# Filler matmuls on the tensor engine in the attention pass and the two plain aggregation passes, with a wider zero tile that feeds them

A Trainium2 kernel in raw Bass, reviewed for correctness before it was run.

## The reference

~~~python
import numpy as np
import jax
import jax.numpy as jnp
def _softmax(x, axis=-1):
    return jax.nn.softmax(x, axis=axis)
def _gelu(x):
    return jax.nn.gelu(x, approximate=True)
def _silu(x):
    return jax.nn.silu(x)
def _sigmoid(x):
    return jax.nn.sigmoid(x)
def _layernorm(x, axis=-1, eps=1e-05):
    m = jnp.mean(x, axis=axis, keepdims=True)
    v = jnp.var(x, axis=axis, keepdims=True)
    return (x - m) / jnp.sqrt(v + eps)
def _scatter_add(tgt, idx, src, axis=0):
    return tgt.at[idx].add(src)
def _segment_sum(src, seg, n):
    return jax.ops.segment_sum(src, seg, n)
kernel_name = 'mk_gnn_resnorm_d4_gnn_r8_40c523'
def setup_inputs(seed: int=0):
    np.random.seed(seed)
    _w = jnp.asarray
    def _rec_inputs():
        import jax
        import jax.numpy as jnp
        _gk = jax.random.key(seed)
        x = -0.0001006 + 1 * jax.random.normal(jax.random.fold_in(_gk, 1), (6250, 96), jnp.float32)
        _s = jax.random.randint(jax.random.fold_in(_gk, 2), (50000,), 0, 6250, jnp.int32)
        _d = jax.random.randint(jax.random.fold_in(_gk, 3), (50000,), 0, 6250, jnp.int32)
        _loop = jnp.arange(6250, dtype=jnp.int32)
        src = jnp.concatenate([_s, _d, _loop])
        dst = jnp.concatenate([_d, _s, _loop])
        _o = jnp.argsort(dst, stable=True)
        src = src[_o]
        dst = dst[_o]
        edge_attr_96 = 5.93493e-05 + 1.00006 * jax.random.normal(jax.random.fold_in(_gk, 12), (106250, 96), jnp.float32)
        edge_weight = jax.random.uniform(jax.random.fold_in(_gk, 14), (106250,), jnp.float32, 0.0, 0.999998)
        return (x, src, dst, edge_attr_96, edge_weight)
    x, src, dst, edge_attr_96, edge_weight = _rec_inputs()
    def _L0_gnn_setup():
        import jax, jax.numpy as jnp
        import numpy as np
        N_NODES = 6250
        N_EDGES = 100000
        IN_DIM = 96
        NUM_HEADS = 8
        HEAD_DIM = IN_DIM // NUM_HEADS
        key = jax.random.key(seed)
        ks = jax.random.split(key, 11)
        s = 1.0 / np.sqrt(IN_DIM)
        return {'x': jax.random.normal(ks[0], (N_NODES, IN_DIM), dtype=jnp.float32), 'edge_index': jax.random.randint(ks[1], (2, N_EDGES), 0, N_NODES, dtype=jnp.int64), 'edge_attr': jax.random.normal(ks[2], (N_EDGES, IN_DIM), dtype=jnp.float32), 'Wq': jax.random.normal(ks[3], (IN_DIM, IN_DIM), dtype=jnp.float32) * s, 'bq': jax.random.normal(ks[4], (IN_DIM,), dtype=jnp.float32) * s, 'Wk': jax.random.normal(ks[5], (IN_DIM, IN_DIM), dtype=jnp.float32) * s, 'bk': jax.random.normal(ks[6], (IN_DIM,), dtype=jnp.float32) * s, 'We': jax.random.normal(ks[7], (IN_DIM, IN_DIM), dtype=jnp.float32) * s, 'be': jax.random.normal(ks[8], (IN_DIM,), dtype=jnp.float32) * s, 'Wv': jax.random.normal(ks[9], (IN_DIM, IN_DIM), dtype=jnp.float32) * s, 'bv': jax.random.normal(ks[10], (IN_DIM,), dtype=jnp.float32) * s}
    _L0_gnn_all = _L0_gnn_setup()
    _L0_gnn_in = {k: v for k, v in _L0_gnn_all.items() if k in ('Wq', 'bq', 'Wk', 'bk', 'We', 'be', 'Wv', 'bv')}
    del _L0_gnn_all
    def _L1_gnn_setup():
        import jax, jax.numpy as jnp
        import numpy as np
        N_NODES = 12500
        N_EDGES = 100000
        D = 96
        BN_EPS = 1e-05
        LEAKY_SLOPE = 0.01
        def _batch_norm(h, gamma, beta):
            mu = h.mean(axis=0)
            var = jnp.mean(jnp.square(h - mu), axis=0)
            return gamma * (h - mu) * jax.lax.rsqrt(var + BN_EPS) + beta
        def _forward(x, edge_index, W_self1, W_neigh1, W_pool, b_pool, W_self2, W_neigh2, g1, beta1, g2, beta2):
            src, dst = (edge_index[0], edge_index[1])
            n = x.shape[0]
            deg = jax.ops.segment_sum(jnp.ones((src.shape[0],), x.dtype), dst, num_segments=n)
            agg_sum = jax.ops.segment_sum(x[src], dst, num_segments=n)
            h_mean = agg_sum / jnp.maximum(deg, 1.0)[:, None]
            out1 = x @ W_self1 + h_mean @ W_neigh1
            out1 = _batch_norm(out1, g1, beta1)
            hp = jax.nn.relu(x @ W_pool + b_pool)
            agg_max = jax.ops.segment_max(hp[src], dst, num_segments=n)
            h_max = jnp.where(deg[:, None] > 0, agg_max, 0.0)
            out2 = x @ W_self2 + h_max @ W_neigh2
            out2 = _batch_norm(out2, g2, beta2)
            return jax.nn.leaky_relu(out1 + out2, negative_slope=LEAKY_SLOPE)
        key = jax.random.key(seed)
        ks = jax.random.split(key, 9)
        x = jax.random.normal(ks[0], (N_NODES, D), dtype=jnp.float32)
        edge_index = jax.random.randint(ks[1], (2, N_EDGES), 0, N_NODES, dtype=jnp.int64)
        s = 0.05
        return {'x': x, 'edge_index': edge_index, 'W_self1': jax.random.normal(ks[2], (D, D), dtype=jnp.float32) * s, 'W_neigh1': jax.random.normal(ks[3], (D, D), dtype=jnp.float32) * s, 'W_pool': jax.random.normal(ks[4], (D, D), dtype=jnp.float32) * s, 'b_pool': jax.random.normal(ks[5], (D,), dtype=jnp.float32) * s, 'W_self2': jax.random.normal(ks[6], (D, D), dtype=jnp.float32) * s, 'W_neigh2': jax.random.normal(ks[7], (D, D), dtype=jnp.float32) * s, 'g1': jnp.ones((D,), jnp.float32), 'beta1': jnp.zeros((D,), jnp.float32), 'g2': jnp.ones((D,), jnp.float32), 'beta2': jnp.zeros((D,), jnp.float32)}
    _L1_gnn_all = _L1_gnn_setup()
    _L1_gnn_in = {k: v for k, v in _L1_gnn_all.items() if k in ('W_self1', 'W_neigh1', 'W_pool', 'b_pool', 'W_self2', 'W_neigh2', 'g1', 'beta1', 'g2', 'beta2')}
    del _L1_gnn_all
    def _L2_gnn_setup():
        import jax, jax.numpy as jnp
        import numpy as np
        N_NODES = 6250
        N_EDGES = 100000
        D_IN = 96
        D_OUT = 96
        key = jax.random.key(seed)
        k1, k2, k3, k4 = jax.random.split(key, 4)
        feat = jax.random.normal(k1, (N_NODES, D_IN), dtype=jnp.float32)
        std = (2.0 / (D_IN + D_OUT)) ** 0.5
        weight = jax.random.normal(k2, (D_IN, D_OUT), dtype=jnp.float32) * std
        bias = jnp.zeros((D_OUT,), dtype=jnp.float32)
        src = jax.random.randint(k3, (N_EDGES,), 0, N_NODES, dtype=jnp.int64)
        dst = jax.random.randint(k4, (N_EDGES,), 0, N_NODES, dtype=jnp.int64)
        return {'feat': feat, 'weight': weight, 'bias': bias, 'src': src, 'dst': dst}
    _L2_gnn_all = _L2_gnn_setup()
    _L2_gnn_in = {k: v for k, v in _L2_gnn_all.items() if k in ('weight', 'bias')}
    del _L2_gnn_all
    def _L3_gnn_setup():
        import jax, jax.numpy as jnp
        import numpy as np
        LN_EPS = 1e-05
        N_NODES = 6250
        N_EDGES = 100000
        IN_DIM = 96
        OUT_DIM = 96
        key = jax.random.key(seed)
        k = jax.random.split(key, 5)
        x = jax.random.normal(k[0], (N_NODES, IN_DIM), dtype=jnp.float32)
        edge_index = jax.random.randint(k[1], (2, N_EDGES), 0, N_NODES, dtype=jnp.int64 if jax.config.read('jax_enable_x64') else jnp.int32)
        edge_weight = jax.random.uniform(k[2], (N_EDGES,), dtype=jnp.float32)
        W = jax.random.normal(k[3], (IN_DIM, OUT_DIM), dtype=jnp.float32) / np.sqrt(IN_DIM)
        bias = jnp.zeros((OUT_DIM,), dtype=jnp.float32)
        gamma = jnp.ones((OUT_DIM,), dtype=jnp.float32)
        beta = jnp.zeros((OUT_DIM,), dtype=jnp.float32)
        return {'x': x, 'edge_index': edge_index, 'edge_weight': edge_weight, 'W': W, 'bias': bias, 'gamma': gamma, 'beta': beta}
    _L3_gnn_all = _L3_gnn_setup()
    _L3_gnn_in = {k: v for k, v in _L3_gnn_all.items() if k in ('W', 'bias', 'gamma', 'beta')}
    del _L3_gnn_all
    return {'x': x, 'src': src, 'dst': dst, 'edge_attr_96': edge_attr_96, 'edge_weight': edge_weight, 'L0_gnn_Wq': _L0_gnn_in['Wq'], 'L0_gnn_bq': _L0_gnn_in['bq'], 'L0_gnn_Wk': _L0_gnn_in['Wk'], 'L0_gnn_bk': _L0_gnn_in['bk'], 'L0_gnn_We': _L0_gnn_in['We'], 'L0_gnn_be': _L0_gnn_in['be'], 'L0_gnn_Wv': _L0_gnn_in['Wv'], 'L0_gnn_bv': _L0_gnn_in['bv'], 'L1_gnn_W_self1': _L1_gnn_in['W_self1'], 'L1_gnn_W_neigh1': _L1_gnn_in['W_neigh1'], 'L1_gnn_W_pool': _L1_gnn_in['W_pool'], 'L1_gnn_b_pool': _L1_gnn_in['b_pool'], 'L1_gnn_W_self2': _L1_gnn_in['W_self2'], 'L1_gnn_W_neigh2': _L1_gnn_in['W_neigh2'], 'L1_gnn_g1': _L1_gnn_in['g1'], 'L1_gnn_beta1': _L1_gnn_in['beta1'], 'L1_gnn_g2': _L1_gnn_in['g2'], 'L1_gnn_beta2': _L1_gnn_in['beta2'], 'L2_gnn_weight': _L2_gnn_in['weight'], 'L2_gnn_bias': _L2_gnn_in['bias'], 'L3_gnn_W': _L3_gnn_in['W'], 'L3_gnn_bias': _L3_gnn_in['bias'], 'L3_gnn_gamma': _L3_gnn_in['gamma'], 'L3_gnn_beta': _L3_gnn_in['beta']}
def reference(x, src, dst, edge_attr_96, edge_weight, L0_gnn_Wq, L0_gnn_bq, L0_gnn_Wk, L0_gnn_bk, L0_gnn_We, L0_gnn_be, L0_gnn_Wv, L0_gnn_bv, L1_gnn_W_self1, L1_gnn_W_neigh1, L1_gnn_W_pool, L1_gnn_b_pool, L1_gnn_W_self2, L1_gnn_W_neigh2, L1_gnn_g1, L1_gnn_beta1, L1_gnn_g2, L1_gnn_beta2, L2_gnn_weight, L2_gnn_bias, L3_gnn_W, L3_gnn_bias, L3_gnn_gamma, L3_gnn_beta):
    import jax
    import jax.numpy as jnp
    def _L0_gnn_ref(x, edge_index, edge_attr, Wq, bq, Wk, bk, We, be, Wv, bv):
        import jax, jax.numpy as jnp
        import numpy as np
        N_NODES = 6250
        N_EDGES = 100000
        IN_DIM = 96
        NUM_HEADS = 8
        HEAD_DIM = IN_DIM // NUM_HEADS
        N = x.shape[0]
        H, D = (NUM_HEADS, HEAD_DIM)
        Q_h = (x @ Wq + bq).reshape(N, H, D)
        K_h = (x @ Wk + bk).reshape(N, H, D)
        V_h = (x @ Wv + bv).reshape(N, H, D)
        E = (edge_attr @ We + be).reshape(-1, H, D)
        src_idx = edge_index[0]
        dst_idx = edge_index[1]
        src = K_h[src_idx]
        dest = Q_h[dst_idx]
        score = src * dest / jnp.sqrt(jnp.asarray(D, x.dtype))
        score = score * E
        score = jnp.exp(jnp.clip(score.sum(-1, keepdims=True), -5.0, 5.0))
        msg = V_h[src_idx] * score
        wV = jax.ops.segment_sum(msg, dst_idx, num_segments=N)
        Z = jax.ops.segment_sum(score, dst_idx, num_segments=N)
        h_out = wV / (Z + 1e-06)
        return h_out.reshape(N, H * D)
    def _L1_gnn_ref(x, edge_index, W_self1, W_neigh1, W_pool, b_pool, W_self2, W_neigh2, g1, beta1, g2, beta2):
        import jax, jax.numpy as jnp
        import numpy as np
        N_NODES = 12500
        N_EDGES = 100000
        D = 96
        BN_EPS = 1e-05
        LEAKY_SLOPE = 0.01
        def _batch_norm(h, gamma, beta):
            mu = h.mean(axis=0)
            var = jnp.mean(jnp.square(h - mu), axis=0)
            return gamma * (h - mu) * jax.lax.rsqrt(var + BN_EPS) + beta
        def _forward(x, edge_index, W_self1, W_neigh1, W_pool, b_pool, W_self2, W_neigh2, g1, beta1, g2, beta2):
            src, dst = (edge_index[0], edge_index[1])
            n = x.shape[0]
            deg = jax.ops.segment_sum(jnp.ones((src.shape[0],), x.dtype), dst, num_segments=n)
            agg_sum = jax.ops.segment_sum(x[src], dst, num_segments=n)
            h_mean = agg_sum / jnp.maximum(deg, 1.0)[:, None]
            out1 = x @ W_self1 + h_mean @ W_neigh1
            out1 = _batch_norm(out1, g1, beta1)
            hp = jax.nn.relu(x @ W_pool + b_pool)
            agg_max = jax.ops.segment_max(hp[src], dst, num_segments=n)
            h_max = jnp.where(deg[:, None] > 0, agg_max, 0.0)
            out2 = x @ W_self2 + h_max @ W_neigh2
            out2 = _batch_norm(out2, g2, beta2)
            return jax.nn.leaky_relu(out1 + out2, negative_slope=LEAKY_SLOPE)
        return _forward(x, edge_index, W_self1, W_neigh1, W_pool, b_pool, W_self2, W_neigh2, g1, beta1, g2, beta2)
    def _L2_gnn_ref(feat, weight, bias, src, dst):
        import jax, jax.numpy as jnp
        import numpy as np
        N_NODES = 6250
        N_EDGES = 100000
        D_IN = 96
        D_OUT = 96
        N = feat.shape[0]
        ones = jnp.ones(src.shape[0], dtype=feat.dtype)
        out_deg = jax.ops.segment_sum(ones, src, num_segments=N)
        in_deg = jax.ops.segment_sum(ones, dst, num_segments=N)
        ci = jnp.clip(out_deg, 1.0, None) ** (-0.5)
        cj = jnp.clip(in_deg, 1.0, None) ** (-0.5)
        msg = feat[src] * ci[src, None]
        agg = jax.ops.segment_sum(msg, dst, num_segments=N) * cj[:, None]
        h = jnp.where(in_deg[:, None] > 0, agg, feat)
        return jnp.matmul(h, weight) + bias
    def _L3_gnn_ref(x, edge_index, edge_weight, W, bias, gamma, beta):
        import jax, jax.numpy as jnp
        import numpy as np
        LN_EPS = 1e-05
        N_NODES = 6250
        N_EDGES = 100000
        IN_DIM = 96
        OUT_DIM = 96
        h = x @ W
        src, dst = (edge_index[0], edge_index[1])
        msgs = h[src] * edge_weight[:, None]
        agg = jax.ops.segment_sum(msgs, dst, num_segments=x.shape[0])
        y = agg + bias
        mu = jnp.mean(y, axis=-1, keepdims=True)
        var = jnp.mean(jnp.square(y - mu), axis=-1, keepdims=True)
        y = (y - mu) * jax.lax.rsqrt(var + LN_EPS)
        return y * gamma + beta
    edge_index = jnp.stack([src, dst])
    x = _layernorm(x + _L0_gnn_ref(x, edge_index, edge_attr_96, L0_gnn_Wq, L0_gnn_bq, L0_gnn_Wk, L0_gnn_bk, L0_gnn_We, L0_gnn_be, L0_gnn_Wv, L0_gnn_bv), axis=-1)
    x = _layernorm(x + _L1_gnn_ref(x, edge_index, L1_gnn_W_self1, L1_gnn_W_neigh1, L1_gnn_W_pool, L1_gnn_b_pool, L1_gnn_W_self2, L1_gnn_W_neigh2, L1_gnn_g1, L1_gnn_beta1, L1_gnn_g2, L1_gnn_beta2), axis=-1)
    x = _layernorm(x + _L2_gnn_ref(x, L2_gnn_weight, L2_gnn_bias, src, dst), axis=-1)
    x = _layernorm(x + _L3_gnn_ref(x, edge_index, edge_weight, L3_gnn_W, L3_gnn_bias, L3_gnn_gamma, L3_gnn_beta), axis=-1)
    return x
_drawn_inputs = setup_inputs
def setup_inputs(seed=0):
    import zlib
    import numpy as np
    out = dict(_drawn_inputs(seed))
    spreads = {'L1_gnn_g1': (1.0, 0.2),
     'L1_gnn_beta1': (0.0, 0.1),
     'L1_gnn_g2': (1.0, 0.2),
     'L1_gnn_beta2': (0.0, 0.1),
     'L2_gnn_bias': (0.0, 0.1),
     'L3_gnn_bias': (0.0, 0.349),
     'L3_gnn_gamma': (1.0, 0.2),
     'L3_gnn_beta': (0.0, 0.1)}
    factors = {'L1_gnn_b_pool': 24.0}
    for name, (base, spread) in spreads.items():
        noise = np.random.default_rng([zlib.crc32(name.encode()), seed]).standard_normal(out[name].shape)
        drawn = base * np.exp(spread * noise) if base else spread * noise
        out[name] = jnp.asarray(drawn.astype(out[name].dtype))
    for name, factor in factors.items():
        out[name] = (out[name] * factor).astype(out[name].dtype)
    return out
~~~

## The kernel before

This version passed the check below.

Parts that the change does not touch are left out, as marked.

~~~python
from contextlib import ExitStack
import concourse.bass as bass
from concourse import mybir
P = 128
TQ = 4
QE = TQ * P
GQ = 4
GP = GQ // 2
GT = GQ * TQ
CT = 5
CN = CT * P
CB = 2
HEADS = 8
RJ = 8
PARTS = 3
LN_EPS = 1e-5
BN_EPS = 1e-5
BN_DIM = 6
ALU = mybir.AluOpType
ACT = mybir.ActivationFunctionType
F32 = mybir.dt.float32
BF16 = mybir.dt.bfloat16
I32 = mybir.dt.int32
AX_X = mybir.AxisListType.X
def node_tiles(n):
    body = CT * CB * P
    return -(-(n + P) // body) * CT * CB
def edge_tiles(e):
    return -(-e // (P * GT)) * GT
class Signal:
    def __init__(self, sem, base):
        self.sem, self.base = sem, base
def wait(eng, signal, value):
    if not isinstance(value, int) or value > 0:
        eng.wait_ge(signal.sem, value + signal.base)
def groups(eng, body, n):
    body(0, n == 1)
    if n > 2:
        with eng.Fori(1, n - 1) as i:
            body(i, False)
    if n > 1:
        body(n - 1, True)
def staged(eng, front, back, n):
    def body(i, last):
        for b in range(CB):
            c = i * CB + b
            front(c, b, i)
            if not isinstance(c, int) or c > 0:
                back(c - 1, (b - 1) % CB, i if b else i - 1)
    groups(eng, body, n)
    back(n * CB - 1, CB - 1, n - 1)
class Steps:
    def __init__(self, eng, signal, base, pin):
        self.eng, self.sem, self.base, self.n, self.pin = eng, signal.sem, base + signal.base, 0, pin
    def did(self, ins):
        ins.then_inc(self.sem, 1)
        self.n += 1
    def settle(self, pinned=False):
        self.eng.wait_ge(self.sem, self.base + self.n)
        if pinned:
            self.eng.sem_inc(self.pin, 1)
def gnn_kernel(nc, N, E, dims, a):
    F = dims["F"]
    NT, ET = node_tiles(N), edge_tiles(E)
    NP, EP = NT * P, ET * P
    NQ, NG = ET // TQ, ET // GT
    NCH, NB = NT // CT, NT // CT // CB
    RP = ET // RJ
    D = F // HEADS
    KV, AGG, PAIR = 2 * F, F + HEADS, 2 * F
    HALF = CN // 2
    assert RP <= P and F % 32 == 0 and F + 1 <= P and NG >= 3 and NB >= 3 and N + P <= NP
    ctx = ExitStack()
    with ctx:
        def sb(name, shape, dt=F32):
            return ctx.enter_context(nc.sbuf_tensor(name, shape, dt))
        def sem(name):
            return ctx.enter_context(nc.semaphore(name))
        def dram(name, shape, dt=F32):
            return nc.dram_tensor(name, shape, dt, kind="Internal").ap()
        kv_table = dram("kv_table", (NP, KV))
        q_table = dram("q_table", (NP, PARTS * F), BF16)
        pair_table = dram("pair_table", (NP, PAIR))
        ci_table = dram("ci_table", (NP, F))
        h_table = dram("h_table", (NP, F))
        sums = [dram(f"sums{n}", (EP, w)) for n, w in enumerate((AGG, PAIR, F, F))]
        rank_rows = dram("rank_rows", (NQ, QE), BF16)
        keep_rows = dram("keep_rows", (NQ, QE), BF16)
        carry_rows = dram("carry_rows", (NQ, QE))
        ident = sb("ident", [P, P])
        iota_row = sb("iota_row", [P, P], BF16)
        zeros = sb("zeros", [P, P], BF16)
        upto = sb("upto", [P, P])
        ones = sb("ones", [P, P])
        iota_col = sb("iota_col", [P, 1])
        x_nodes = sb("x_nodes", [P, NT, F])
        rank_col = sb("rank_col", [P, ET])
        weight_col = sb("weight_col", [P, ET])
        src_lo = sb("src_lo", [P, ET])
        src_hi = sb("src_hi", [P, ET])
        dst_lo = sb("dst_lo", [P, ET])
        dst_hi = sb("dst_hi", [P, ET])
        starts = sb("starts", [1, ET], I32)
        wide = sb("wide", [P, 2, NP])
        w_qkv = sb("w_qkv", [F + 1, 3 * F])
        w_e = sb("w_e", [F + 1, F])
        w_pool = sb("w_pool", [F + 1, F])
        w_s1 = sb("w_s1", [F, F])
        w_s2 = sb("w_s2", [F, F])
        w_n1 = sb("w_n1", [F, F])
        w_n2 = sb("w_n2", [F, F])
        w_2 = sb("w_2", [F + 1, F])
        w_3 = sb("w_3", [F, F])
        bn_par = sb("bn_par", [F, 4])
        row_par = sb("row_par", [P, 3, F])
        src_idx = sb("src_idx", [P, GQ, TQ], I32)
        rows = sb("rows", [P, GQ, TQ, KV])
        attr = sb("attr", [F + 1, GQ, QE])
        rank_row = sb("rank_row", [P, GQ, QE], BF16)
        keep_row = sb("keep_row", [F, GQ, QE], BF16)
        carry = sb("carry", [P, GQ, QE])
        q_win = sb("q_win", [P, GQ, TQ, PARTS * F], BF16)
        out_rows = sb("out_rows", [P, GQ, TQ, KV])
        pick = sb("pick", [P, 2, QE], BF16)
        same = sb("same", [P, 2, TQ, P])
        prod = sb("prod", [P, TQ, F])
        score = sb("score", [P, TQ, HEADS])
        msg = sb("msg", [P, 2, TQ, AGG])
        scanned = sb("scanned", [F, 2, QE])
        hot_lo = sb("hot_lo", [P, 2, TQ, P], BF16)
        hot_hi = sb("hot_hi", [P, 2, TQ, NT], BF16)
        node_idx = sb("node_idx", [P, CB, CT], I32)
        got = sb("got", [P, CB, CT, KV])
        table = sb("table", [P, CB, CT, KV])
        q_parts = [got[:, b].bitcast(BF16)[:, :, 0:PARTS * F] for b in range(CB)]
        z_inv = sb("z_inv", [P, CT, HEADS])
        h_a = sb("h_a", [P, CT, F])
        h_b = sb("h_b", [P, CT, F])
        x_new = sb("x_new", [P, CB, CT, F])
        stats = sb("stats", [P, 2, CT, BN_DIM])
        mean_var = sb("mean_var", [P, 2, CT, 2])
        dev = sb("dev", [P, 2, CT])
        rdev = sb("rdev", [P, 2, CT])
        shift = sb("shift", [P, 2, CT])
        h_cols = sb("h_cols", [F + 1, 2, CN])
        cols = [h_cols[:, 0, :], h_cols[:, 1, :]] + [attr[:].rearrange("f k e -> f (k e)")[:, m * CN:(m + 1) * CN] for m in range(2)]
        bn_stat = sb("bn_stat", [F, 2, NCH * 2, BN_DIM])
        bn_mv = sb("bn_mv", [F, 2, 2])
        bn_a = sb("bn_a", [F, 8])
        count = sb("count", [P, NT])
        running = sb("running", [P, NT])
        degree = sb("degree", [P, 8, NT])
        last_edge = sb("last_edge", [P, 4, NT], I32)
        eps_z = sb("eps_z", [P, 1])
        has_in, no_in, r_mean, c_in, c_out, deg_in, tmp_a, tmp_b = (degree[:, n, :] for n in range(8))
        row_of_node = last_edge[:, 3, :]
        bank = [ctx.enter_context(nc.psum_tensor(f"bank{n}", [P, 512], F32)) for n in range(8)]
        W = RJ * P
        flat = wide[0:RP].rearrange("p a n -> p (a n)")
        edge_i = flat[:, 0:W].bitcast(I32)
        prev_i = flat[:, W:2 * W].bitcast(I32)
        carry_f = flat[:, W:2 * W]
        rank_f, new_f, hold_f, keep_f = (flat[:, m * W:(m + 1) * W] for m in range(2, 6))
        rank_b = same[0:RP, 0].rearrange("p j e -> p (j e)").bitcast(BF16)
        keep_b = same[0:RP, 1].rearrange("p j e -> p (j e)").bitcast(BF16)
        whole = [h_a, h_b]
        def quad(b, w):
            return b[:, 0:TQ * w].rearrange("p (j f) -> p j f", j=TQ)
# ... lines 169 to 171 left out
        made_steps = sem("made_steps")
        ready = sem("ready")
        pin = sem("pin")
        held = sem("held")
# ... lines 176 to 269 left out
        W_LOADS = 6 + 5 + 4 + 3
        PREP = 9
        WIN_SP = 2
# ... lines 273 to 433 left out
                        wait(pool, s.msg_done, i * GQ + k + 1)
                    else:
                        wait(pool, s.agg_done, (i * GQ + k + 1) * TQ)
                    pool.sem_inc(held, 1)
                    quad_gather(k)
            groups(pool, body, NG - 1)
        def node_phase_pool(pool, n, width):
            ph = phases[n]
            at = {1: 0, 2: 1, 4: 2, 5: 3}[n]
            for h in range(GP):
                wait(pool, passes[at].out[h], 16 * NG)
            def body(i, last):
                for b in range(CB):
                    wait(pool, ph.idx_ready, i * CB + b + 1)
                    pool.sem_inc(held, 1)
                    for t in range(CT):
                        gather(pool, got[:, b, t, 0:width], sums[at], node_idx[:, b, t:t + 1], ph.got_in[b].sem)
            groups(pool, body, NB)
        @block.gpsimd
        def _(pool):
            pool.memset(ident[:], 0.0).then_inc(made_steps, 1)
            pool.wait_ge(made_steps, 1)
            pool.affine_select(out=ident[:], in_=ident[:], compare_op=ALU.not_equal, fill=1.0, base=0,
                               pattern=[[-1, P]], channel_multiplier=1).then_inc(made, 1)
            pool.iota(iota_row[:], [[1, P]], base=0, channel_multiplier=0, allow_small_or_imprecise_dtypes=True).then_inc(made, 1)
            pool.iota(iota_col[:], [[0, 1]], base=0, channel_multiplier=1, allow_small_or_imprecise_dtypes=True).then_inc(made, 1)
            pool.wait_ge(ready, 7)
            pool.affine_select(out=upto[:], in_=ones[:], compare_op=ALU.is_ge, fill=0.0, base=0,
                               pattern=[[1, P]], channel_multiplier=-1).then_inc(made, 1)
            edge_pass_pool(pool, 0)
            node_phase_pool(pool, 1, AGG)
            edge_pass_pool(pool, 1)
            node_phase_pool(pool, 2, PAIR)
            edge_pass_pool(pool, 2)
            node_phase_pool(pool, 4, F)
            edge_pass_pool(pool, 3)
            node_phase_pool(pool, 5, F)
        @block.tensor
        def _(pe):
            pe.wait_ge(s_qkv, 16 * 6)
            pe.wait_ge(made, 4)
            pe.wait_ge(ready, 7)
            ph = phases[0]
            def qkv(i, last):
                for b in range(CB):
                    c = i * CB + b
                    wait(pe, ph.x_in[b], (i + 1) * 16)
                    for t in range(CT):
                        wait(pe, ph.act, (c - 1) * CT + t + 1)
                        pe.matmul(bank[t][:, 0:3 * F], h_cols[:, b, t * P:(t + 1) * P], w_qkv[:], start=True, stop=True).then_inc(ph.pe.sem, 1)
            groups(pe, qkv, NB)
            pe.wait_ge(s_weights, 16 * W_LOADS)
            wait(pe, prep, PREP)
            for j in range(RJ):
                tr = pe.transpose(bank[5 + j // 4][:, (j % 4) * P:(j % 4) * P + RP], rank_f[:, j * P:(j + 1) * P], ident[0:RP, 0:RP])
            tr.then_inc(ranks_turned, 1)
            def aggregate(s, q, i, k, n, between=None):
                width = AGG if n == 0 else F
                wait(pe, s.same_done, q + 1)
                if n == 0:
                    wait(pe, s.msg_done, q + 1)
                wait(pe, s.carry_in[k // 2], (i + 1) * 16)
                for j in range(TQ):
                    acc = bank[4 + j % 2][:, 0:width]
                    wait(pe, s.copied, q * TQ + j - 1)
                    values = msg[:, k % 2, j, :] if n == 0 else rows[:, k, j, 0:F]
                    pe.matmul(acc, same[:, k % 2, j, :], values, start=True, stop=False)
                    if between:
                        between(j)
                    wait(pe, s.copied, q * TQ + j)
                    pk, pj = (k, j - 1) if j else ((k - 1) % GQ, TQ - 1)
                    pe.matmul(acc, carry[:, k, j * P:(j + 1) * P], out_rows[:, pk, pj, 0:width],
                              start=False, stop=True).then_inc(s.agg_done.sem, 1)
            hist = bank[7][:, 0:NT]
            def clear_counts():
                pe.matmul(hist, zeros[:], iota_row[:, 0:NT], start=True, stop=False, skip_group_check=True)
            def count_nodes(s, q, k):
                wait(pe, s.hot_done, q + 1)
                for j in range(TQ):
                    mm = pe.matmul(hist, hot_lo[:, k % 2, j, :], hot_hi[:, k % 2, j, :], start=False, stop=False, skip_group_check=True)
                mm.then_inc(s.hist_done.sem, 1)
            s0 = passes[0]
            clear_counts()
            def factors(q, i, k, j):
                if j == 0:
                    wait(pe, s0.attr_in[k // 2], (i + 1) * 16)
                    wait(pe, s0.prod_done, q - 1)
                    wait(pe, s0.pick_done, q + 1)
                    wait(pe, s0.win_in[k], (i + 1) * 16 * TQ)
                pe.matmul(quad(bank[k % 2], F)[:, j, :], attr[:, k, j * P:(j + 1) * P], w_e[:], start=True, stop=True)
                for m in range(PARTS):
                    mm = pe.matmul(quad(bank[2 + k % 2], F)[:, j, :], pick[:, k % 2, j * P:(j + 1) * P],
                                   q_win[:, k, j, m * F:(m + 1) * F], start=(m == 0), stop=(m == PARTS - 1))
                if j == TQ - 1:
                    mm.then_inc(s0.q_done.sem, 1)
            def attention(i, last):
                for k in range(GQ):
                    q = i * GQ + k
                    more = not (last and k == GQ - 1)
                    def ahead(j, q=q, k=k):
                        factors(q + 1, i if k < GQ - 1 else i + 1, (k + 1) % GQ, j)
                    if isinstance(q, int) and q == 0:
                        for j in range(TQ):
                            ahead(j)
                    else:
                        aggregate(s0, q - 1, i if k else i - 1, (k - 1) % GQ, 0, ahead if more else None)
                        count_nodes(s0, q - 1, (k - 1) % GQ)
            for j in range(TQ):
                factors(0, 0, 0, j)
            groups(pe, attention, NG)
            aggregate(s0, NQ - 1, NG - 1, GQ - 1, 0)
            count_nodes(s0, NQ - 1, GQ - 1)
            pe.wait_ge(last_found, 1)
            pe.matmul(bank[6][:, 0:NT], upto[:], deg_in, start=True, stop=True)
            pe.matmul(bank[6][:, NT:2 * NT], ones[:], deg_in, start=True, stop=True).then_inc(deg_sums, 1)
            def turn(b0, src, ph_sem=None):
                for t in range(CT):
                    tr = pe.transpose(bank[b0 + t // 4][0:F, (t % 4) * P:(t % 4 + 1) * P], src[:, t, :], ident[:])
                return tr
            ph = phases[1]
            def turn1(c, b, i):
                wait(pe, ph.x_done, c + 1)
                wait(pe, ph.cols, c)
                turn(0, x_new[:, b]).then_inc(ph.turned.sem, 1)
            def products1(c, b, i):
                wait(pe, ph.cols, c + 1)
                wait(pe, ph.table_done, c)
                for t in range(CT):
                    pe.matmul(five(bank[2])[:, t, :], cols[b][:, t * P:(t + 1) * P], w_pool[:], start=True, stop=True)
                for m, w in enumerate((w_s1, w_s2)):
                    for h in range(2):
                        mm = pe.matmul(bank[3 + 2 * m + h][0:F, 0:HALF], w[:], cols[b][0:F, h * HALF:(h + 1) * HALF], start=True, stop=True)
                mm.then_inc(ph.mult.sem, 1)
            staged(pe, turn1, products1, NB)
            s1 = passes[1]
            clear_counts()
            def sage(i, last):
                for k in range(GQ):
                    q = i * GQ + k
                    wait(pe, s1.rows_in[k], (i + 1) * 16 * TQ)
                    wait(pe, s1.scan_done, q - 1)
                    for j in range(TQ):
                        tr = pe.transpose(bank[k % 2][0:F, j * P:(j + 1) * P], rows[:, k, j, F:PAIR], ident[:])
                    tr.then_inc(s1.turn_done.sem, 1)
                    aggregate(s1, q, i, k, 1)
                    count_nodes(s1, q, k)
                    wait(pe, s1.scan_done, q + 1)
                    wait(pe, s1.max_copied, q - 1)
                    for j in range(TQ):
                        tr = pe.transpose(quad(bank[2 + k % 2], F)[:, j, :], scanned[:, k % 2, j * P:(j + 1) * P], ident[0:F, 0:F])
                    tr.then_inc(s1.back_done.sem, 1)
            groups(pe, sage, NG)
            ph = phases[2]
            def turn2(c, b, i):
                wait(pe, ph.h_done, c + 1)
                wait(pe, ph.cols, c)
                turn(0, h_a)
                turn(2, h_b).then_inc(ph.turned.sem, 1)
            def products2(c, b, i):
                wait(pe, ph.cols, c + 1)
                wait(pe, ph.x_done, c)
                for m, w in enumerate((w_n1, w_n2)):
                    for h in range(2):
                        mm = pe.matmul(bank[4 + 2 * m + h][0:F, 0:HALF], w[:], cols[2 * b + m][0:F, h * HALF:(h + 1) * HALF], start=True, stop=True)
                mm.then_inc(ph.mult.sem, 1)
            pe.wait_ge(deg_done, 1)
            staged(pe, turn2, products2, NB)
            ph = phases[3]
            def nodes3(i, last):
                for b in range(CB):
                    c = i * CB + b
                    wait(pe, ph.h_done, c + 1)
                    wait(pe, ph.used, c - 1)
                    for t in range(CT):
                        tr = pe.transpose(five(bank[b])[:, t, :], cols[b][0:F, t * P:(t + 1) * P], ident[0:F, 0:F])
                    tr.then_inc(ph.pe.sem, 1)
            groups(pe, nodes3, NB)
            def plain(n):
                s = passes[n]
                def body(i, last):
                    for k in range(GQ):
                        wait(pe, s.rows_in[k], (i + 1) * 16 * TQ)
                        aggregate(s, i * GQ + k, i, k, n)
                groups(pe, body, NG)
            plain(2)
            ph = phases[4]
            def products4(c, b, i):
                wait(pe, ph.h_done, c + 1)
                wait(pe, ph.cols, c)
                turn(0, h_a).then_inc(ph.turned.sem, 1)
                wait(pe, ph.cols, c + 1)
                wait(pe, ph.x_done, c - 1)
                for t in range(CT):
                    mm = pe.matmul(five(bank[2 + b])[:, t, :], cols[0][:, t * P:(t + 1) * P], w_2[:], start=True, stop=True)
                mm.then_inc(ph.mult.sem, 1)
            def products4_x(c, b, i):
                wait(pe, ph.x_done, c + 1)
                wait(pe, ph.cols_x, c)
                turn(4, x_new[:, b]).then_inc(ph.turned_x.sem, 1)
                wait(pe, ph.cols_x, c + 1)
                wait(pe, ph.table_done, c)
                for t in range(CT):
                    mm = pe.matmul(five(bank[6])[:, t, :], cols[1][0:F, t * P:(t + 1) * P], w_3[:], start=True, stop=True)
                mm.then_inc(ph.mult_x.sem, 1)
            staged(pe, products4, products4_x, NB)
            plain(3)
        @block.scalar
        def _(act):
            ph = phases[0]
            def qkv(i, last):
                for b in range(CB):
                    c = i * CB + b
                    wait(act, ph.used, c - 1)
                    wait(act, ph.chunk_out[b], i * 32)
                    for t in range(CT):
                        wait(act, ph.pe, c * CT + t + 1)
                        act.mul(whole[b][:, t, :], bank[t][:, 0:F], float(D) ** -0.5)
                        act.copy(table[:, b, t, :], bank[t][:, F:3 * F]).then_inc(ph.act.sem, 1)
            groups(act, qkv, NB)
            def copy_tile(s, q, i, k, j, width):
                wait(act, s.agg_done, q * TQ + j + 1)
                if j == 0:
                    wait(act, s.out[k // 2], i * 16)
                act.copy(out_rows[:, k, j, 0:width], bank[4 + j % 2][:, 0:width]).then_inc(s.copied.sem, 1)
            s0 = passes[0]
            act.wait_ge(s_first, 16)
            def attention(i, last):
                for k in range(GQ):
                    q = i * GQ + k
                    behind = not isinstance(q, int) or q > 0
                    pk, pi = (k - 1) % GQ, (i if k else i - 1)
                    if behind:
                        copy_tile(s0, q - 1, pi, pk, 0, AGG)
                    wait(act, s0.clip_done, q + 1)
                    wait(act, s0.msg_done, q - 1)
                    act.activation(quad(bank[6], HEADS * 2)[:, :, (k % 2) * HEADS:(k % 2 + 1) * HEADS], score[:], ACT.Exp)
                    act.activation(msg[:, k % 2, :, F:AGG], score[:], ACT.Exp).then_inc(s0.exp_done.sem, 1)
                    for j in range(TQ):
                        if behind and j > 0:
                            copy_tile(s0, q - 1, pi, pk, j, AGG)
                        if j >= WIN_SP and not last:
                            wait(act, s0.q_done, q + 1)
                            load_window(act, q + GQ, k, j)
            groups(act, attention, NG)
            for j in range(TQ):
                copy_tile(s0, NQ - 1, NG - 1, GQ - 1, j, AGG)
            def root(ph, c, second=False):
                m = 1 if second else 0
                wait(act, ph.var_done_2 if second else ph.var_done, c)
                act.activation(dev[:, m], mean_var[:, m, :, 1], ACT.Sqrt, bias=eps_z[:, 0:1]).then_inc((ph.dev_done_2 if second else ph.dev_done).sem, 1)
            def normalise(ph, out, src, c, second=False):
                m = 1 if second else 0
                wait(act, ph.scale_done_2 if second else ph.scale_done, c)
                for t in range(CT):
                    ins = act.activation(out[:, t, :], src[:, t, :], ACT.Identity, bias=shift[:, m, t:t + 1], scale=rdev[:, m, t:t + 1])
                return ins
            def columns(b0, dst):
                act.copy(dst[0:F, 0:4 * P], bank[b0][0:F, :])
                return act.copy(dst[0:F, 4 * P:CN], bank[b0 + 1][0:F, 0:P])
# ... lines 693 to 724 left out
                groups(act, body, NG)
            plain(1)
            act.wait_ge(deg_ready, 2)
            act.activation(tmp_b, tmp_a, ACT.Sqrt).then_inc(deg_root, 1)
            ph = phases[2]
            def nodes2(i, last):
                for b in range(CB):
                    c = i * CB + b
                    wait(act, ph.turned, c + 1)
                    wait(act, ph.mult, c - 1)
                    columns(0, cols[2 * b])
                    columns(2, cols[2 * b + 1]).then_inc(ph.cols.sem, 1)
            groups(act, nodes2, NB)
            act.wait_ge(bn_ready, 1)
            act.activation(bn_a[:, 0:2], bn_mv[:, :, 1], ACT.Sqrt, bias=eps_z[0:F, 0:1]).then_inc(bn_root, 1)
            ph = phases[3]
            def scale3(c, b):
                wait(act, ph.pe, c - 1)
                act.activation(cols[b][0:F, :], wide[0:F, 0, bass.ds(c * CN, CN)], ACT.Identity, bias=bn_a[:, 6:7], scale=bn_a[:, 2:3]).then_inc(ph.cols.sem, 1)
            def next_scale3(c, b, i):
                if not isinstance(c, int) or c < NCH - 1:
                    scale3(c + 1, 1 - b)
            def norm3(c, b, i):
                root(ph, c + 1)
                here = x_nodes[:, bass.ds(c * CT, CT), :]
                normalise(ph, here, h_b, c + 1).then_inc(ph.act.sem, 1)
                wait(act, ph.act, c + 1)
                wait(act, ph.chunk_out[b], i * 16)
                for t in range(CT):
                    ins = act.mul(table[:, b, t, 0:F], x_nodes[:, bass.ds(c * CT + t, 1), :].rearrange("p o f -> p (o f)"), c_out[:, bass.ds(c * CT + t, 1)])
                ins.then_inc(ph.x_done.sem, 1)
            act.wait_ge(bn_ready, 2)
            act.wait_ge(deg_done, 2)
            scale3(0, 0)
            staged(act, next_scale3, norm3, NB)
            plain(2)
            ph = phases[4]
            def columns4(c, b, i):
                wait(act, ph.turned, c + 1)
                wait(act, ph.mult, c)
                columns(0, cols[0]).then_inc(ph.cols.sem, 1)
            def out4(c, b, i):
                root(ph, c + 1)
                wait(act, ph.x_done, c + 1)
                act.copy(x_nodes[:, bass.ds(c * CT, CT), :], x_new[:, b]).then_inc(ph.kept.sem, 1)
                wait(act, ph.turned_x, c + 1)
                columns(4, cols[1]).then_inc(ph.cols_x.sem, 1)
                wait(act, ph.mult_x, c + 1)
                wait(act, ph.chunk_out[b], i * 16)
                act.copy(table[:, b, :, 0:F], five(bank[6])).then_inc(ph.table_done.sem, 1)
            staged(act, columns4, out4, NB)
            plain(3)
            ph = phases[5]
            def nodes5(i, last):
                for b in range(CB):
                    c = i * CB + b
                    behind = not isinstance(c, int) or c > 0
                    root(ph, c + 1)
                    if behind:
                        root(ph, c, True)
                    wait(act, ph.x_done, c - 1)
                    normalise(ph, x_new[:, b], whole[b], c + 1).then_inc(ph.act.sem, 1)
                    if behind:
                        out5(c - 1, 1 - b, i if b else i - 1)
            def out5(c, b, i):
                wait(act, ph.chunk_out[b], i * 16)
                normalise(ph, table[:, b, :, 0:F], x_new[:, b], c + 1, True).then_inc(ph.x_done.sem, 1)
            groups(act, nodes5, NB)
            root(ph, NCH, True)
            out5(NCH - 1, CB - 1, NB - 1)
        @block.vector
        def _(dve):
            dve.memset(ones[:], 1.0).then_inc(ready, 1)
            dve.memset(carry[:], 0.0).then_inc(ready, 1)
            dve.memset(out_rows[:, GQ - 1, :, :], 0.0).then_inc(ready, 1)
            dve.memset(eps_z[:], LN_EPS).then_inc(ready, 1)
            dve.memset(zeros[:], 0.0).then_inc(ready, 1)
            dve.memset(attr[F:F + 1, :, :], 1.0).then_inc(ready, 1)
            dve.memset(h_cols[F:F + 1, :, :], 1.0).then_inc(ready, 1)
            dve.wait_ge(ready, 7)
            dve.wait_ge(made, 4)
            dve.sem_inc(pin, 1)
            def tiled(t):
                return t.rearrange("p (j e) -> p j e", j=RJ)
            st = Steps(dve, prep, 0, pin)
            dve.wait_ge(s_edges, 32)
            st.did(dve.tensor_tensor(keep_f, edge_i, prev_i, ALU.is_equal))
            st.did(dve.tensor_tensor(new_f, edge_i, prev_i, ALU.not_equal))
            st.did(dve.memset(hold_f, 1.0))
            st.settle()
            st.did(dve.memset(tiled(hold_f)[:, :, 0:1], 0.0))
            st.did(dve.memset(tiled(new_f)[:, :, 0:1], 0.0))
            st.settle()
            st.did(dve.tensor_tensor_scan(rank_f, hold_f, new_f, 0.0, ALU.mult, ALU.add))
            st.did(dve.tensor_copy(keep_b, keep_f))
            st.settle()
            st.did(dve.tensor_copy(rank_b, rank_f))
            st.did(dve.scalar_tensor_tensor(out=tiled(carry_f), in0=tiled(rank_f), scalar=0.0,
                                            in1=tiled(keep_f)[:, :, 0:1].to_broadcast([RP, RJ, P]),
                                            op0=ALU.is_equal, op1=ALU.mult))
            assert st.n == PREP
            ph = phases[0]
            def split(i, last):
                for b in range(CB):
                    c = i * CB + b
                    st = Steps(dve, ph.dve, c * 5, pin)
                    wait(dve, ph.act, (c + 1) * CT)
                    wait(dve, ph.chunk_out[b], i * 32)
                    rest = whole[b][:]
                    part = [q_parts[b][:, :, m * F:(m + 1) * F] for m in range(PARTS)]
                    st.did(dve.tensor_copy(part[0], rest))
                    st.settle()
                    st.did(dve.tensor_tensor(rest, rest, part[0], ALU.subtract))
                    st.settle()
                    st.did(dve.tensor_copy(part[1], rest))
                    st.settle()
                    st.did(dve.tensor_tensor(rest, rest, part[1], ALU.subtract))
                    st.settle()
                    st.did(dve.tensor_copy(part[2], rest))
                    st.settle()
                    dve.sem_inc(ph.used.sem, 1)
                    dve.sem_inc(ph.x_done.sem, 1)
            groups(dve, split, NB)
            dve.wait_ge(ranks_turned, 1)
            by_j = rank_col[:].rearrange("p (r j) -> p j r", j=RJ)
            for j in range(RJ):
                cp = dve.tensor_copy(by_j[:, j, :], bank[5 + j // 4][:, (j % 4) * P:(j % 4) * P + RP])
            cp.then_inc(ranked, 1)
            dve.wait_ge(s_src, 32)
            for lo, hi in ((src_lo, src_hi), (dst_lo, dst_hi)):
                dve.tensor_scalar(hi[:].bitcast(I32), lo[:].bitcast(I32), P.bit_length() - 1, None, ALU.arith_shift_right).then_inc(src_step, 1)
            dve.wait_ge(src_step, 2)
            for lo in (src_lo, dst_lo):
                dve.tensor_scalar(lo[:].bitcast(I32), lo[:].bitcast(I32), P - 1, None, ALU.bitwise_and).then_inc(src_step, 1)
            dve.wait_ge(src_step, 4)
            for part in (src_lo, src_hi, dst_lo, dst_hi):
                dve.tensor_copy(part[:], part[:].bitcast(I32)).then_inc(src_step, 1)
            dve.wait_ge(src_step, 8)
            dve.wait_ge(ranked, 1)
            def same_runs(s, q, i, k, n):
                wait(dve, s.agg_done, (q - 1) * TQ)
                for j in range(TQ):
                    at = bass.ds(q * TQ + j, 1)
                    mine, theirs = rank_col[:, at], rank_row[:, k, j * P:(j + 1) * P]
                    if n == 3:
                        ins = dve.tensor_scalar(same[:, k % 2, j, :], theirs, mine, weight_col[:, at], ALU.is_equal, ALU.mult)
                    else:
                        ins = dve.tensor_scalar(same[:, k % 2, j, :], theirs, mine, None, ALU.is_equal)
                ins.then_inc(s.same_done.sem, 1)
            def one_hot(s, q, k, lo, hi):
                wait(dve, s.hist_done, q - 1)
                for j in range(TQ):
                    at = bass.ds(q * TQ + j, 1)
# ... lines 878 to 950 left out
            def moments(st, ph, src, second=False):
# ... lines 952 to 954 left out
                st.did(ins)
                st.settle(True)
                for t in range(CT):
                    ins = dve.bn_aggr(mean_var[:, m, t, :], stats[:, m, t, :])
# ... lines 959 to 1151 left out
            def residual5(c, b):
# ... lines 1153 to 1161 left out
                wait(dve, ph.x_done, c)
                moments(st, ph, y, True)
                return st
            def nodes5(i, last):
                for b in range(CB):
# ... lines 1167 to 1173 left out
                    if behind:
                        scales(second, ph, c, True)
                        assert second.n == 6
            first_indices(ph)
            groups(dve, nodes5, NB)
            scales(residual5(NCH - 1, CB - 1), ph, NCH, True)
_WEIGHTS = ['L0_gnn_Wq', 'L0_gnn_bq', 'L0_gnn_Wk', 'L0_gnn_bk', 'L0_gnn_We', 'L0_gnn_be', 'L0_gnn_Wv', 'L0_gnn_bv',
            'L1_gnn_W_self1', 'L1_gnn_W_neigh1', 'L1_gnn_W_pool', 'L1_gnn_b_pool', 'L1_gnn_W_self2',
# ... lines 1182 to 1212 left out
def kernel(**inputs):
# ... lines 1214 to 1217 left out
    args = {name: nc.dram_tensor("in_" + name, v.shape, mybir.dt.from_np(v.dtype), kind="ExternalInput").ap()
            for name, v in arrays.items()}
    nt = node_tiles(n)
    args["out"] = nc.dram_tensor("out", (P, nt, f), F32, kind="ExternalOutput").ap()
# ... lines 1222 to 1225 left out
~~~

## The change

The edge passes leave the tensor engine idle between short bursts of matmuls, so its clock gate falls back to half rate. The change adds `keep_clock(n)`, which issues zero-by-zero bf16 matmuls into columns of `bank[7]` that no result uses in these passes. It runs two of them after each histogram step in the loop of the attention pass and two inside each aggregation step of the plain passes. `zeros` becomes the first half of a new `zeros_row` tile, so that the filler has a 256-column moving operand.

~~~diff
--- before.py
+++ after.py
@@ -88,9 +88,10 @@
         keep_rows = dram("keep_rows", (NQ, QE), BF16)
         carry_rows = dram("carry_rows", (NQ, QE))
         ident = sb("ident", [P, P])
         iota_row = sb("iota_row", [P, P], BF16)
-        zeros = sb("zeros", [P, P], BF16)
+        zeros_row = sb("zeros_row", [P, 2 * P], BF16)
+        zeros = zeros_row[:, 0:P]
         upto = sb("upto", [P, P])
         ones = sb("ones", [P, P])
         iota_col = sb("iota_col", [P, 1])
         x_nodes = sb("x_nodes", [P, NT, F])
@@ -506,8 +507,11 @@
                               start=False, stop=True).then_inc(s.agg_done.sem, 1)
             hist = bank[7][:, 0:NT]
             def clear_counts():
                 pe.matmul(hist, zeros[:], iota_row[:, 0:NT], start=True, stop=False, skip_group_check=True)
+            def keep_clock(n):
+                for _ in range(n):
+                    pe.matmul(bank[7][:, P:P + 2 * P], zeros[:], zeros_row[:], start=True, stop=True, skip_group_check=True)
             def count_nodes(s, q, k):
                 wait(pe, s.hot_done, q + 1)
                 for j in range(TQ):
                     mm = pe.matmul(hist, hot_lo[:, k % 2, j, :], hot_hi[:, k % 2, j, :], start=False, stop=False, skip_group_check=True)
@@ -537,8 +541,9 @@
                             ahead(j)
                     else:
                         aggregate(s0, q - 1, i if k else i - 1, (k - 1) % GQ, 0, ahead if more else None)
                         count_nodes(s0, q - 1, (k - 1) % GQ)
+                        keep_clock(2)
             for j in range(TQ):
                 factors(0, 0, 0, j)
             groups(pe, attention, NG)
             aggregate(s0, NQ - 1, NG - 1, GQ - 1, 0)
@@ -612,9 +617,9 @@
                 s = passes[n]
                 def body(i, last):
                     for k in range(GQ):
                         wait(pe, s.rows_in[k], (i + 1) * 16 * TQ)
-                        aggregate(s, i * GQ + k, i, k, n)
+                        aggregate(s, i * GQ + k, i, k, n, lambda j: keep_clock(2))
                 groups(pe, body, NG)
             plain(2)
             ph = phases[4]
             def products4(c, b, i):
@@ -797,9 +802,9 @@
             dve.memset(ones[:], 1.0).then_inc(ready, 1)
             dve.memset(carry[:], 0.0).then_inc(ready, 1)
             dve.memset(out_rows[:, GQ - 1, :, :], 0.0).then_inc(ready, 1)
             dve.memset(eps_z[:], LN_EPS).then_inc(ready, 1)
-            dve.memset(zeros[:], 0.0).then_inc(ready, 1)
+            dve.memset(zeros_row[:], 0.0).then_inc(ready, 1)
             dve.memset(attr[F:F + 1, :, :], 1.0).then_inc(ready, 1)
             dve.memset(h_cols[F:F + 1, :, :], 1.0).then_inc(ready, 1)
             dve.wait_ge(ready, 7)
             dve.wait_ge(made, 4)
~~~

## The check

The check is the build for the chip, then a run in the instruction-level simulator with its race detector on. The run must end, and the outputs must be finite and agree with the reference within bounds. The ways it can end:

A. it passes
B. a data race: two accesses to the same memory (SBUF, PSUM or DRAM) that nothing orders, a PSUM bank conflict among them
C. a semaphore race: a wait that different increments can meet, or an increment or clear that is not ordered with a wait and can change what the wait sees
D. deadlock or hang: instructions wait on each other for ever, whether the build finds the cycle, the simulator stops, or the run times out
E. NaN or inf turns up in an output or on the way
F. wrong values: finite, but they differ from the reference by more than the check allows
G. a read of memory that was never written or still holds another tile's data, or an access out of bounds
H. the build refuses the kernel: no space, an operand or instruction that the hardware rules do not allow, or a check of the builder such as low-precision accumulation
I. the chip stops the program with an error

## The review, before the run

Sizes first. With N = 6250, `node_tiles` gives NT = 50. With E = 106250, ET = 832, NQ = 208 and NG = 52.

**Bank 7 in the attention pass (highest risk).** `hist = bank[7][:, 0:NT]` holds columns 0 to 49. `clear_counts()` opens it once with `start=True`. `count_nodes` then adds four matmuls per quad with `start=False`, for all 208 quads. This is one accumulation kept open over the whole pass.

`keep_clock(2)` now follows `count_nodes(s0, q - 1, ...)` in the loop. It writes `bank[7][:, P:P + 2 * P]`, columns 128 to 383, with `start=True`. The data columns are disjoint from `hist`, but the written bits are not protected by that. The Trainium skill, "PSUM — Partial Sum Buffer", says a starting matmul clears the bits of the whole 2 KiB bank in every quadrant it writes, and leaves the data alone. The filler writes 128 partitions, so all four quadrants are cleared.

Tracing the counts:
- Quad 0 accumulates onto the cleared histogram, then the filler clears the bits.
- Quad 1, j = 0 finds clear bits on columns 0 to 49 and overwrites. Tiles j = 1 to 3 add.
- The same repeats after each of quads 0 to 206.
- The final `count_nodes(s0, NQ - 1, GQ - 1)` also overwrites first.

`hist` therefore ends with only the last quad: 512 edge slots of 106496, of which 246 are padding. That leaves about 266 real edges, or some sixteen nodes at an average in-degree of 17. Every real node has a self loop, so its in-degree should be at least 1, yet nearly all read zero.

`skip_group_check=True` stands on the filler and on the histogram's matmuls, so no group check will object.

**Consequence.** `deg_in` feeds the `upto` and `ones` prefix matmuls, which by their shape give the last-edge rows used by the gathers from `sums`. It is also the in-degree for the mean and for the convolution's normalisation. Wrong rows and wrong degrees reach every layer. The closing layer norms keep values finite but do not restore them. A prefix of zero could give row -1 for low nodes. If the unseen index code does not clamp it, the symptom would be an out-of-bounds gather instead.

**Plain passes.** `lambda j: keep_clock(2)` runs between the two matmuls of `acc`, which lies in bank 4 or 5, so that group's bits are untouched. No histogram is open there. Phase 2 used bank 7 in `products2`. Its readers finish before `bn_ready`, on which the scalar engine's phase 3 work depends, and `nodes3` precedes `plain(2)`. Phase 4 stays in banks 0 to 6.

**Sage pass.** It reopens `hist` with `clear_counts()` and calls no filler, so the out-degree count is intact.

**Races and bank conflicts.** Fillers run on the tensor engine in program order with `count_nodes`. In pass 0 the vector engine needs `hist` only after the final count. No filler follows that count before `pe.wait_ge(last_found, 1)`. Safe.

**Semaphores.** The fillers carry no increment. `hist_done` still rises once per quad through `mm.then_inc` inside `count_nodes`, and `agg_done` still sits on the second matmul. All waits keep their values. No deadlock seen.

**Initialisation.** `dve.memset(zeros_row[:], 0.0)` covers all 256 columns. The tensor engine waits for `ready` 7 before any use. No unwritten read and no NaN from the filler.

**Build.** Stationary 128x128 and moving 128x256 are both bf16. The output ends at column 384 of 512. `zeros[:]` on a sliced view is ordinary indexing. SBUF grows by 256 bytes per partition. Summing the visible tiles gives about 210,500 bytes against roughly 212,992 usable, so it is tight but fits.

**Least trusted place:** `keep_clock(2)` after `count_nodes` in `attention`, sharing bank 7 with the open histogram.

A 5%, B 2%, C 1%, D 1%, E 2%, F 81%, G 5%, H 2%, I 1%.

Forecast: F.

## The result

The version gave wrong values.

~~~text
output 0 (6250, 96): relative error 1.165e+00 (under 2e-2 is asked for); farthest at (5405, 33): 2.734583616256714 for -3.118967056274414
~~~

## The repair

A later version passed the same check. Against the failing version:

~~~diff
--- before.py
+++ after.py
@@ -501,22 +501,22 @@
                     pe.matmul(acc, same[:, k % 2, j, :], values, start=True, stop=False)
                     if between:
                         between(j)
                     wait(pe, s.copied, q * TQ + j)
                     pk, pj = (k, j - 1) if j else ((k - 1) % GQ, TQ - 1)
                     pe.matmul(acc, carry[:, k, j * P:(j + 1) * P], out_rows[:, pk, pj, 0:width],
                               start=False, stop=True).then_inc(s.agg_done.sem, 1)
             hist = bank[7][:, 0:NT]
             def clear_counts():
-                pe.matmul(hist, zeros[:], iota_row[:, 0:NT], start=True, stop=False, skip_group_check=True)
+                pe.matmul(bank[7][:, 0:2 * P], zeros, zeros_row[:], start=True, stop=False, skip_group_check=True)
             def keep_clock(n):
                 for _ in range(n):
-                    pe.matmul(bank[7][:, P:P + 2 * P], zeros[:], zeros_row[:], start=True, stop=True, skip_group_check=True)
+                    pe.matmul(bank[7][:, 0:2 * P], zeros, zeros_row[:], start=False, stop=False, skip_group_check=True)
             def count_nodes(s, q, k):
                 wait(pe, s.hot_done, q + 1)
                 for j in range(TQ):
                     mm = pe.matmul(hist, hot_lo[:, k % 2, j, :], hot_hi[:, k % 2, j, :], start=False, stop=False, skip_group_check=True)
                 mm.then_inc(s.hist_done.sem, 1)
             s0 = passes[0]
             clear_counts()
             def factors(q, i, k, j):
                 if j == 0:
~~~

## Why

The fault is `start=True` in the filler `pe.matmul(bank[7][:, P:P + 2 * P], zeros[:], zeros_row[:], start=True, stop=True, skip_group_check=True)`, combined with the call `keep_clock(2)` after `count_nodes` in `attention`.

`hist = bank[7][:, 0:NT]` is one accumulation held open for the whole pass. `clear_counts()` opens it once with `start=True`. Each of the NQ = 208 quads then adds four matmuls with `start=False`.

The filler writes columns 128 to 383, which do not overlap columns 0 to 49. That does not help. A starting matmul clears the written bits of the whole 2 KiB bank in every 32-partition quadrant it writes, and the filler writes all 128 partitions (the Trainium skill, "PSUM — Partial Sum Buffer").

The order of events on the tensor engine:
- At q = 0 the loop only runs `ahead(j)`. For q = 1 to 207 it runs `count_nodes(s0, q - 1, ...)` and then two fillers, so fillers follow the counts of quads 0 to 206.
- After each pair of fillers the data in `hist` stands but its bits are clear.
- In the next `count_nodes`, the j = 0 matmul finds clear bits and overwrites all 50 columns. The matmuls for j = 1, 2 and 3 add to that.
- The last `count_nodes(s0, NQ - 1, GQ - 1)` stands outside the loop and also begins by overwriting.

So `hist` ends with the 512 slots of the last quad instead of all 106,496. Every real node has a self loop, yet nearly every degree comes out zero. `deg_in` feeds the prefix matmuls with `upto` and `ones`, which by their shape give the row numbers used to gather from `sums`; the code between is not printed. Degrees also scale two of the layers. The results stay finite but are built from wrong degrees and probably wrong rows, which fits a relative error of 1.165e+00 and a farthest element of opposite sign.

In the repair, `start=False` in `keep_clock` is the cure. A filler without the start flag clears nothing. Where a bit is set it adds zero, and where a bit is clear it writes zero. It now covers columns 0 to 255, `hist` included, and adding zero to the counts leaves them unchanged. This removes the cause; it does not merely quiet the check.

Widening `clear_counts` to `bank[7][:, 0:2 * P]` gives the fillers a region that was opened and zeroed beforehand. By the rule for clear bits it does not look necessary for right values. Moving the filler columns alone would not help: with `start=True` on columns 0 to 255, the filler would erase the counts outright. `stop=False` and `zeros` in place of `zeros[:]` do not bear on the fault.

The smallest change would be `start=False` on the filler at its old columns (not run). The two repaired lines were run only together.

The fillers in the plain passes share the function, but no histogram is open there and nothing later reads what they wrote. They are not part of the fault by the code, though they were not run alone.

The error message shows only the output. It does not settle how much of the error comes from wrong rows and how much from wrong degrees, nor what the row numbers became.

## On a chip

The same wrong counts would come out of a chip, with no error raised. This rests on the Trainium skill, "PSUM — Partial Sum Buffer", which reports as measured on trn2 that a second starting matmul in a bank and quadrant makes the open group overwrite its partial sum. The kernel itself was not run on a chip here.

## The review in hindsight

The review found the fault and chose the right letter. The deciding step was to separate data columns from written bits: "The data columns are disjoint from `hist`, but the written bits are not protected by that." It then counted the trips and reached the end state, a histogram holding only the last quad.

It also tied the lost counts to the row numbers through `deg_in`. The out-of-bounds gather was left as a side possibility because the index code was not printed. The run ended in finite values, as forecast.

Nothing in the evidence contradicts the clearing of the plain passes and the sage pass. The repair keeps fillers in the plain passes and passes the check, but they no longer set the start flag, so the original fillers there were not tested apart.

## What to carry to other kernels

When a matmul is added to a PSUM bank, look for any accumulation still open in that bank and in the quadrants it writes, not only for overlapping columns. A start flag clears the written bits of the whole bank there, and the open sum then restarts silently at its next matmul. The repair here lets the filler add zeros without the start flag; in another kernel, check which written bits such a matmul finds and sets, and what data lies in the quadrants and columns it touches. Take special care where a group check is switched off.
